# A change to a kernel

A Trainium2 kernel in raw Bass. Each change is traced through the code before it is run; then its result is given, and at the end why.

## The inputs

From the reference program:

~~~python
kernel_name = 'mk_adaln_d1_jaxref_r8_2fb051'
~~~

The reference program's inputs, by name, type and shape:

~~~text
L0_attn_x: float32 [4, 1024, 128]
L0_attn_Wq: float32 [128, 128]
L0_attn_bq: float32 [128]
L0_attn_Wk: float32 [128, 128]
L0_attn_bk: float32 [128]
L0_attn_Wv: float32 [128, 128]
L0_attn_bv: float32 [128]
L0_attn_Wo: float32 [128, 128]
L0_attn_bo: float32 [128]
L0_ffn_wqkv: float32 [2, 128, 1536]
L0_ffn_q_scale: float32 [2, 64]
L0_ffn_k_scale: float32 [2, 64]
L0_ffn_wo: float32 [2, 512, 128]
L0_ffn_ln_g: float32 [2, 128]
L0_ffn_ln_b: float32 [2, 128]
L0_ffn_w1: float32 [2, 128, 682]
L0_ffn_b1: float32 [2, 682]
L0_ffn_w2: float32 [2, 341, 128]
L0_ffn_b2: float32 [2, 128]
L0_c: float32 [4, 128]
L0_wmod: float32 [128, 768]
~~~

## The kernel

This version passes the check below. Parts that the changes do not touch are left out, as marked.

~~~python
from contextlib import ExitStack
from itertools import chain
import numpy as np
import concourse.bass as bass
from concourse import mybir
F32 = mybir.dt.float32
BF16 = mybir.dt.bfloat16
ALU = mybir.AluOpType
ACT = mybir.ActivationFunctionType
AX = mybir.AxisListType
P = 128
B, N, D = 4, 1024, 128
H, HD = 16, 8
TOK = B * N
CH = 512
NCH = TOK // CH
TPC = CH // P
TPB = N // P
GH = 4
# ... lines 20 to 23 left out
SROWS = HD * len(QROWS)
MROWS = 3
HROWS = SROWS + MROWS
HALF = P // 2
VW = 2 * HD
ATT_SCALE = float(1.0 / np.sqrt(np.float32(HD)))
EPS = 1e-5
LH, LD = 8, 64
INNER = LH * LD
WINDOW = 64
HID = 341
HCH = ((0, 128), (128, 128), (256, HID - 256))
DEPTH = 2
TILES = DEPTH * B * TPB
CHUNKS = DEPTH * NCH
LAYER = TILES // DEPTH
V_RING = 5
QK_SCALE = 8.0
ROOT_HALF = float(np.sqrt(0.5))
NORM_SHIFT = 16
# ... lines 44 to 49 left out
        for par in range(2):
# ... lines 51 to 60 left out
def prep_phase(nc, t, dram):
    with ExitStack() as ctx:
        def sb(name, shape, dt=F32):
            return ctx.enter_context(nc.sbuf_tensor(name, shape, dt))
        def sem(name):
            return ctx.enter_context(nc.semaphore(name))
# ... lines 67 to 104 left out
        v_kept = sem("v_kept")
# ... lines 106 to 179 left out
        def _(dve):
# ... lines 181 to 185 left out
            nc.vector.tensor_tensor(silu_c[:, :], t["c_t"][:, :], c_rec[:, :], ALU.mult).then_inc(silu_step, 1)
# ... lines 187 to 194 left out
            for s in (1, 4):
                nc.vector.tensor_scalar(mod[:, s, :], mod[:, s, :], 1.0, None, ALU.add).then_inc(mod_step, 1)
# ... lines 197 to 205 left out
            for n, s in enumerate((2, 5)):
                nc.vector.scalar_tensor_tensor(out=mod[:, s, :], in0=gate_sign[:, n], scalar=-1.0,
                                               in1=gate_abs[:, n], op0=ALU.add, op1=ALU.mult).then_inc(mod_step, 1)
# ... lines 209 to 216 left out
            def batch(b, last):
                for i in range(2):
# ... lines 219 to 222 left out
                    nc.vector.tensor_scalar(h_mod[:, i], h_mod[:, i], mod[:, 1, bass.ds(b, 1)],
                                            mod[:, 0, bass.ds(b, 1)], ALU.mult, ALU.add).then_inc(h_ready, 1)
                if not last:
                    keep_x(b + 1)
                for i in range(2):
                    dve.wait_ge(v_ready, 2 * b + (i + 1))
                    nc.vector.tensor_copy(t["v_all"][:, bass.ds((2 * b + i) * TPC, TPC), :],
                                          bank_cv[i][:, :].rearrange("p (t f) -> p t f", t=TPC)).then_inc(v_kept, 1)
                    for w, bank in enumerate((bank_q[i], bank_vk[i])):
                        dve.wait_ge(high_ready, 4 * b + (2 * i + w + 1))
                        dve.wait_ge(low_ready, 4 * b + (2 * i + w + 1))
                        nc.vector.scalar_tensor_tensor(out=rest[:, i, w], in0=bank[:, :],
                                                       scalar=t["bias4"][:, w:w + 1],
                                                       in1=t["qk_parts"][:, w, 0, bass.ds((2 * b + i) * CH, CH)],
                                                       op0=ALU.add, op1=ALU.subtract).then_inc(rest_ready, 1)
# ... lines 238 to 242 left out
        def _(pe):
# ... lines 244 to 251 left out
            def turn_x(b):
                for i in range(2):
                    pe.wait_ge(x_loaded[i], 16 * b + 16)
                    for k in range(TPC):
                        mm = nc.tensor.transpose(bank_x[i][:, k * P:(k + 1) * P], x_tok[:, i, k, :],
                                                 t["identity"][:, :])
                    mm.then_inc(x_turned, 1)
            def batch(b, first=False, last=False):
                for i in range(2):
                    pe.wait_ge(x_kept, 2 * b + (i + 1))
                    if not first:
                        pe.wait_ge(v_kept, 2 * b + (i - 1))
                    nc.tensor.matmul(bank_cv[i][:, :], t["center"][:, :], t["x_t"][:, bass.ds((2 * b + i) * CH, CH)],
                                     start=True, stop=True).then_inc(centred, 1)
# ... lines 266 to 269 left out
                    nc.tensor.matmul(bank_vk[i][:, :], t["mean"][:, :], rstd[:, i], start=True, stop=True
                                     ).then_inc(var_ready, 1)
                if not last:
                    turn_x(b + 1)
                for i in range(2):
                    pe.wait_ge(h_ready, 2 * b + (i + 1))
                    pe.wait_ge(rstd_ready, 2 * b + (i + 1))
                    for k in range(TPC):
                        mm = nc.tensor.matmul(bank_cv[i][:, k * P:(k + 1) * P], h_mod[:, i, k * P:(k + 1) * P],
                                              t["wv"][:, :], start=True, stop=True)
                    mm.then_inc(v_ready, 1)
# ... lines 281 to 289 left out
def attention_phase(nc, t, dram):
    KT = N // P
# ... lines 292 to 304 left out
    with ExitStack() as ctx:
        def sb(name, shape, dt=F32):
            return ctx.enter_context(nc.sbuf_tensor(name, shape, dt))
        def sem(name):
            return ctx.enter_context(nc.semaphore(name))
# ... lines 310 to 316 left out
        ps_max = [ctx.enter_context(nc.psum_tensor(f"ps_max{i}", [P, 2, CH], F32)) for i in range(2)]
        ps_score = [ctx.enter_context(nc.psum_tensor(f"ps_score{i}", [P, CH], F32)) for i in range(BANKS)]
        ps_out = ctx.enter_context(nc.psum_tensor("ps_out", [P, CH], F32))
# ... lines 320 to 337 left out
        def slot_at(n, i, final):
            c, at = n // KT, GH * (n % KT) + i
# ... lines 340 to 355 left out
        for c, (at, n) in enumerate(HCH):
# ... lines 357 to 365 left out
        def _(sp):
# ... lines 367 to 370 left out
            def place_rows(g, j, c):
# ... lines 372 to 375 left out
                for h in range(GH):
                    at = HALF * (h % 2) + SROWS
# ... lines 378 to 405 left out
        def _(pool):
# ... lines 407 to 411 left out
            def negative_parts(g, c):
# ... lines 413 to 417 left out
                nc.gpsimd.tensor_tensor(max_rest[:, c], row_max[:, c], high, ALU.add).then_inc(part_step, 1)
# ... lines 419 to 421 left out
                nc.gpsimd.tensor_tensor(max_rest[:, c], max_rest[:, c], mid, ALU.add).then_inc(part_step, 1)
# ... lines 423 to 453 left out
        def _(act):
# ... lines 455 to 458 left out
            def keep_out(g, c):
                act.wait_ge(values_done, BLOCKS * g + (KT * (c + 1) + RING))
                act.wait_ge(out_placed[c], OUT_INC * g + 1)
                nc.scalar.activation(head_out[:, c], ps_out[:, :], ACT.Copy).then_inc(out_kept, 1)
            def keep_rows(g, c, count):
                act.wait_ge(bank_ready, count)
                act.wait_ge(rows_placed[c], ROWS_INC * g + 1)
                nc.scalar.activation(max_rows[:, c, :], ps_score[TURN % BANKS][0:GH * MROWS, 0:CH // 2].bitcast(BF16),
                                     ACT.Copy).then_inc(bank_read, 1)
            def batch(b, first=False, last=False):
                for j in range(NG):
                    g = NG * b + j
                    final = last and j == NG - 1
                    for n in range(BLOCKS):
                        act.wait_ge(values_done, BLOCKS * g + (n + 1))
                        for i, h in enumerate(HEADS):
# ... lines 475 to 479 left out
                            nc.scalar.activation(probs[:, n % RING, h], ps_score[slot % BANKS][:, :], ACT.Exp,
                                                 scale=ATT_SCALE).then_inc(bank_read, 1)
# ... lines 482 to 490 left out
        def _(dve):
# ... lines 492 to 494 left out
            def first_pass(g):
                for c in range(2):
                    for k in range(POS):
                        q, pair, par = tile_at(k)
# ... lines 499 to 515 left out
        def _(pe):
            def first_pass(g, j, b, begin, end, first=False):
                for c in range(2):
                    for k in range(POS):
# ... lines 520 to 525 left out
                        q, pair, par = tile_at(k)
                        q += c * QT
                        rows = slice(HALF * par, HALF * par + SROWS)
                        for half in range(2):
                            if half:
                                yield
                            mm = nc.tensor.matmul(ps_max[k % 2][:, half, :],
# ... lines 533 to 535 left out
                        mm.then_inc(max_scores, 1)
                        yield
            def turn_rows(g, c, count=None):
# ... lines 539 to 541 left out
                for q in range(QT):
                    mm = nc.tensor.transpose(
                        ps_score[TURN % BANKS][0:GH * MROWS, 0:CH // 2].bitcast(BF16)[:, q * P:(q + 1) * P],
                        max_parts[:, c, q].rearrange("p h k -> p (h k)"), t["identity_bf"][:, :])
                mm.then_inc(bank_ready, 1)
            def scores(g, j, n, i, final, first):
                h = HEADS[i]
                pair, par = h // 2, h % 2
# ... lines 550 to 558 left out
            def values(g, j, n, final=False):
# ... lines 560 to 563 left out
                for h in range(GH):
                    mm = nc.tensor.matmul(ps_out[32 * h:32 * h + VW, :], t["v_slots"][:, j, k, h, :],
                                          probs[:, n % RING, h], start=(k == 0), stop=(k == KT - 1))
                mm.then_inc(values_done, 1)
# ... lines 568 to 600 left out
def finish_attention_phase(nc, t, dram):
    with ExitStack() as ctx:
        def sb(name, shape, dt=F32):
            return ctx.enter_context(nc.sbuf_tensor(name, shape, dt))
        def sem(name):
            return ctx.enter_context(nc.semaphore(name))
# ... lines 607 to 665 left out
        def _(act):
            nc.scalar.preload_act_table_set(TABLE_SET)
            act.wait_ge(ga_ready, 1)
            for first, second, third in slots():
                if second is not None:
# ... lines 671 to 674 left out
                    nc.scalar.activation(gated[:, i], bank_attn[i][:, :], ACT.Identity,
                                         scale=minus_ga[:, n // 2:n // 2 + 1], bias=t["ga_bias"][:, n // 2:n // 2 + 1]
                                         ).then_inc(gated_ready, 1)
                if first is not None:
# ... lines 679 to 683 left out
                    nc.scalar.activation(inverse[:, i], denom[:, b, cols], ACT.Ln).then_inc(den_logged, 1)
                    act.wait_ge(den_logged, n + 1)
                    nc.scalar.activation(inverse[:, i], inverse[:, i], ACT.Exp, scale=-1.0).then_inc(guessed, 1)
                if third is not None:
# ... lines 688 to 694 left out
                    nc.scalar.activation(rstd[:, i], rstd[:, i], ACT.Exp, scale=-0.5).then_inc(rstd_ready, 1)
                if second is not None:
# ... lines 697 to 700 left out
                    nc.scalar.activation(squares[:, i], bank_c[i][:, :], ACT.Square).then_inc(squared, 1)
        @block.vector
        def _(dve):
            nc.vector.tensor_scalar(minus_ga[:, :], t["mod"][:, 2, :], -1.0, None, ALU.mult).then_inc(ga_ready, 1)
            for first, second, third in slots():
# ... lines 706 to 721 left out
                if third is not None:
                    n, i = third, third % 2
                    b, at = n // 2, 1 + i * CH
# ... lines 725 to 728 left out
                    nc.vector.tensor_scalar(t["xa"][:, b, at:at + CH], normed[:, i], t["mod"][:, 4, b:b + 1],
                                            t["mod"][:, 3, b:b + 1], ALU.mult, ALU.add).then_inc(input_ready, 1)
# ... lines 731 to 745 left out
                    nc.tensor.matmul(bank_var[i][:, :], t["mean"][:, :], squares[:, i], start=True, stop=True
                                     ).then_inc(var_ready, 1)
# ... lines 748 to 752 left out
                    nc.tensor.matmul(bank_c[i][:, :], t["center"][:, :], t["x_t"][:, n * CH:(n + 1) * CH],
                                     start=True, stop=True).then_inc(centred, 1)
def after(engine, sem, count):
    if not (isinstance(count, int) and count <= 0):
        engine.wait_ge(sem, count)
def transformer_phase(nc, t, out):
    with ExitStack() as ctx:
        def sb(name, shape, dt=F32):
            return ctx.enter_context(nc.sbuf_tensor(name, shape, dt))
        def sem(name):
            return ctx.enter_context(nc.semaphore(name))
        wqkv, wout, w1, w2, b1, b2, ln_g, ln_b, table, masks = (t[name] for name in (
            "wqkv", "wout", "w1", "w2", "b1", "b2", "ln_g", "ln_b", "table", "masks"))
        shifted = sb("shifted", [P, 2, CH])
        squares = sb("f_squares", [P, 2 * INNER])
        norms = sb("norms", [P, 2, 2 * LH])
        clipped = sb("clipped", [P, 2, 2 * LH])
        log_norm = sb("log_norm", [P, 2, 2 * LH])
        inv_norm = sb("inv_norm", [P, 2, 2 * LH])
        norm_bias = sb("norm_bias", [P, 1])
        unit = sb("unit", [P, 2, 2 * INNER])
        turn_sin = sb("turn_sin", [P, 2 * INNER])
        turned = sb("turned", [P, 2, 2 * INNER])
        q_t = sb("q_t", [P, 2, 4, P])
        k_t = sb("k_t", [P, 4, WINDOW + N])
        v_aug = sb("v_aug", [P, V_RING, LH, LD + 1])
        v_mix = sb("v_mix", [P, V_RING, LH, LD + 1])
        top = sb("top", [P, 2, LH])
        probs = sb("f_probs", [P, 2, LH, P])
        probs_t = sb("probs_t", [P, 2, LH, P])
        inv_sum = sb("inv_sum", [P, 2, LH])
# ... lines 784 to 790 stand in the diff
        hidden = sb("hidden", [P, 3, CH])
# ... lines 792 to 799 stand in the diff
        turn_done = sem("turn_done")
        sim_done = sem("sim_done")
        probs_turned = sem("probs_turned")
        values_done = sem("f_values_done")
        heads_turned = sem("heads_turned")
        squared = sem("f_squared")
        normed_in = sem("normed_in")
# ... lines 807 to 813 left out
        turn_kept = sem("turn_kept")
        v_kept = sem("f_v_kept")
        v_mixed = [sem(f"v_mixed{i}") for i in range(2)]
        top_ready = sem("top_ready")
        sim_shifted = sem("sim_shifted")
        exp_ready = sem("exp_ready")
        probs_kept = sem("probs_kept")
        inv_sum_ready = sem("inv_sum_ready")
        heads_ready = sem("heads_ready")
        heads_kept = sem("heads_kept")
        shift_ready = [sem(f"shift_ready{i}") for i in range(2)]
# ... lines 825 to 831 stand in the diff
        mid_rstd_ready = sem("mid_rstd_ready")
        mid_half_ready = sem("mid_half_ready")
        mid_step = sem("mid_step")
        mid_normed = sem("mid_normed")
        mid_h_ready = sem("mid_h_ready")
        gate_done = sem("gate_done")
        gate_kept = sem("gate_kept")
        gelu_ready = sem("gelu_ready")
        linear_done = sem("linear_done")
        hidden_ready = sem("hidden_ready")
# ... lines 842 to 847 left out
        block = ctx.enter_context(nc.Block())
        def tile(s, offset):
            return s - offset if 0 <= s - offset < TILES else None
        def chunk(s, offset):
            c, late = divmod(s - offset, TPC)
            return c if late == 0 and 0 <= c < CHUNKS else None
        def place(c):
            l, rest = divmod(c, NCH)
            b, par = divmod(rest, 2)
            return l, b, par, 1 + par * CH
        def layer_buffers(l):
            return (t["xa"], t["xb"]) if l == 0 else (t["xb"], t["xa"])
        def own_rows(n):
            return shifted[:, (n // TPC) % 2, (n % TPC) * P:(n % TPC + 1) * P]
# ... lines 862 to 868 left out
        def _(sp):
            def shift(c):
                l, b, par, at = place(c)
# ... lines 872 to 880 left out
            for n in range(TILES):
                if n % TPC == 1 and n // TPC + 1 < CHUNKS:
                    shift(n // TPC + 1)
                i, ahead = n % V_RING, (n + 1) % V_RING
                sp.wait_ge(v_kept, n + 1)
                after(sp, values_done, n + 2 - V_RING)
                after(sp, v_mixed[n % 2], 32 * (n // 2))
                for dst, src in ((v_mix[0:64, ahead], v_aug[64:P, i]), (v_mix[64:P, i], v_aug[0:64, i])):
# ... lines 889 to 892 left out
                             ).then_inc(stored[m % 2], 16)
            for i in range(2):
                sp.wait_ge(stored[i], 16 * (NCH // 2))
        @block.tensor
        def _(pe):
            def project_v(n):
# ... lines 899 to 907 stand in the diff
                for w in range(2):
                    mm = nc.tensor.matmul(ps_qk[:, w * INNER:(w + 1) * INNER], own_rows(n),
                                          wqkv[:, n // LAYER, w * INNER:(w + 1) * INNER], start=True, stop=True)
                mm.then_inc(qk_done, 1)
# ... lines 912 to 917 stand in the diff
                mm.then_inc(turn_done, 1)
            def similarity(n):
                i = n % TPB
                pe.wait_ge(turn_kept, n + 1)
                after(pe, heads_ready, n - 1)
                for win in range(2):
                    for bank in range(2):
                        at = slice(64 * bank, 64 * bank + 64)
                        mask = masks[at, 1 if i == 0 and win == 0 else 0, :]
                        nc.tensor.matmul(ps_sim[64 * win:64 * win + 64, bank, :], t["identity_bf"][at, at],
                                         mask.rearrange("p (a k) -> p a k", a=1).broadcast_to((64, 4, P)),
                                         start=True, stop=False, skip_group_check=True)
                for h in range(LH):
                    at = slice(64 * (h % 2), 64 * (h % 2) + 64)
                    for win in range(2):
                        first = P * i + WINDOW * win
                        mm = nc.tensor.matmul(ps_sim[64 * win:64 * win + 64, h % 2, (h // 2) * P:(h // 2 + 1) * P],
                                              q_t[at, n % 2, h // 2, 64 * win:64 * win + 64],
                                              k_t[at, h // 2, first:first + P],
                                              start=False, stop=True, skip_group_check=True)
                mm.then_inc(sim_done, 1)
# ... lines 939 to 945 stand in the diff
                                             t["identity"][:, :])
                mm.then_inc(probs_turned, 1)
            def weigh_values(n):
                i = n % V_RING
                pe.wait_ge(probs_kept, n + 1)
                after(pe, v_mixed[(n - 1) % 2], 32 * ((n - 1) // 2 + 1))
                pe.wait_ge(v_mixed[n % 2], 32 * (n // 2 + 1))
                pe.wait_ge(sim_shifted, min(n + 2, TILES))
                if n + 1 >= TILES:
                    pe.wait_ge(heads_ready, n)
                for h in range(LH):
                    out = ps_sim[:, h // 4, (h % 4) * (LD + 1):(h % 4 + 1) * (LD + 1)]
                    nc.tensor.matmul(out[0:64], probs_t[:, n % 2, h, 0:64], v_mix[:, i, h, :],
                                     start=True, stop=True)
                    mm = nc.tensor.matmul(out[64:P], probs_t[:, n % 2, h, 64:P], v_aug[:, i, h, :],
                                          start=True, stop=True)
# ... lines 962 to 972 stand in the diff
                l = place(c)[0]
# ... lines 974 to 1011 stand in the diff
                pe.wait_ge(total_ready, m + 1)
                if m == 0:
                    pe.wait_ge(unit_ready, TILES)
                after(pe, o_kept, m - 1)
                for k in range(TPC):
# ... lines 1017 to 1058 stand in the diff
                turn_rows(m)
        @block.scalar
        def _(act):
# ... lines 1062 to 1068 stand in the diff
                after(act, normed_in, n)
                nc.scalar.activation(squares[:, :], ps_qk[:, :], ACT.Square).then_inc(squared, 1)
            def invert_norms(n):
                act.wait_ge(clipped_ready, n + 1)
                nc.scalar.activation(log_norm[:, n % 2, :], clipped[:, n % 2, :], ACT.Ln,
                                     scale=float(2 ** NORM_SHIFT)).then_inc(log_ready, 1)
                act.wait_ge(log_ready, n + 1)
                after(act, unit_ready, n - 1)
                nc.scalar.activation(inv_norm[:, n % 2, :], log_norm[:, n % 2, :], ACT.Exp, scale=-0.5,
                                     bias=norm_bias[:, :]).then_inc(inv_norm_ready, 1)
            def keep_qk(n):
                i = n % TPB
                act.wait_ge(turn_done, n + 1)
                after(act, sim_done, n - 1)
                src = ps_turn[:, :].rearrange("p (w a k) -> p w a k", w=2, a=4)
                nc.scalar.activation(k_t[:, :, WINDOW + P * i:WINDOW + P * (i + 1)], src[:, 1], ACT.Copy)
                nc.scalar.activation(q_t[:, n % 2], src[:, 0], ACT.Copy).then_inc(turn_kept, 1)
            def exponentials(n):
                act.wait_ge(sim_shifted, n + 1)
                flat = probs[:, n % 2].rearrange("p h k -> p (h k)")
                nc.scalar.activation(flat, flat, ACT.Exp, scale=QK_SCALE).then_inc(exp_ready, 1)
            def keep_probs(n):
                act.wait_ge(probs_turned, n + 1)
                after(act, values_done, n - 1)
                nc.scalar.activation(probs_t[:, n % 2].rearrange("p h k -> p (h k)"), ps_turn[:, :], ACT.Copy
                                     ).then_inc(probs_kept, 1)
            def keep_heads(n):
# ... lines 1096 to 1109 stand in the diff
                act.wait_ge(mid_rstd_ready, c + 1)
                nc.scalar.activation(mid_half[:, :], mid_sq[:, :], ACT.Square, scale=ROOT_HALF).then_inc(mid_half_ready, 1)
            def scale_mid(c):
# ... lines 1113 to 1126 stand in the diff
                act.wait_ge(gate_kept, 3 * c + 3)
                nc.scalar.activation(hidden[:, 0:2, :], hidden[:, 0:2, :], ACT.Gelu).then_inc(gelu_ready, 1)
                nc.scalar.activation(hidden[0:width, 2, :], hidden[0:width, 2, :], ACT.Gelu).then_inc(gelu_ready, 1)
                nc.scalar.preload_act_table_set(TABLE_SET)
            def keep_rows(m):
                act.wait_ge(o_turned, m + 1)
                if m == 0:
                    act.wait_ge(rotated, TILES)
# ... lines 1135 to 1169 stand in the diff
                keep_rows(m)
        @block.vector
        def _(dve):
            def sum_norms(n):
                dve.wait_ge(squared, n + 1)
                nc.vector.tensor_reduce(norms[:, n % 2, :], squares[:, :].rearrange("p (h d) -> p h d", d=LD),
                                        AX.X, ALU.add).then_inc(normed_in, 1)
                dve.wait_ge(normed_in, n + 1)
                after(dve, log_ready, n - 1)
                nc.vector.tensor_scalar(clipped[:, n % 2, :], norms[:, n % 2, :], 1e-24, None, ALU.max
                                        ).then_inc(clipped_ready, 1)
            def unit_qk(n):
                dve.wait_ge(inv_norm_ready, n + 1)
                guess, step = inv_norm[:, n % 2, :], norms[:, n % 2, :]
                nc.vector.scalar_tensor_tensor(out=step, in0=guess, scalar=-0.5, in1=guess,
                                               op0=ALU.mult, op1=ALU.mult).then_inc(norm_step, 1)
                dve.wait_ge(norm_step, 3 * n + 1)
                nc.vector.tensor_tensor(step, step, clipped[:, n % 2, :], ALU.mult).then_inc(norm_step, 1)
                dve.wait_ge(norm_step, 3 * n + 2)
                nc.vector.scalar_tensor_tensor(out=guess, in0=step, scalar=1.5, in1=guess,
                                               op0=ALU.add, op1=ALU.mult).then_inc(norm_step, 1)
                dve.wait_ge(norm_step, 3 * n + 3)
                after(dve, rotated, n - 1)
                nc.vector.tensor_tensor(
                    unit[:, n % 2, :].rearrange("p (h d) -> p h d", d=LD),
                    ps_qk[:, :].rearrange("p (h d) -> p h d", d=LD),
                    guess.rearrange("p (h a) -> p h a", a=1).broadcast_to((P, 2 * LH, LD)),
                    ALU.mult).then_inc(unit_ready, 1)
            def shift_sims(n):
                dve.wait_ge(sim_done, n + 1)
                sims = ps_sim[:, :, :].rearrange("p a (h k) -> p h a k", k=P)
                nc.vector.tensor_reduce(top[:, n % 2, :].rearrange("p (h a) -> p h a", a=2), sims, AX.X, ALU.max
                                        ).then_inc(top_ready, 1)
                dve.wait_ge(top_ready, n + 1)
                after(dve, probs_turned, n - 1)
                nc.vector.tensor_tensor(probs[:, n % 2].rearrange("p (h a) k -> p h a k", a=2), sims,
                                        top[:, n % 2, :].rearrange("p (h a b) -> p h a b", a=2, b=1)
                                        .broadcast_to((P, LH // 2, 2, P)), ALU.subtract).then_inc(sim_shifted, 1)
            def divide_heads(n):
                dve.wait_ge(values_done, n + 1)
                outs = ps_sim[:, :, 0:4 * (LD + 1)].rearrange("p a (h d) -> p a h d", d=LD + 1)
                share = inv_sum[:, n % 2, :].rearrange("p (a h d) -> p a h d", a=2, d=1)
                nc.vector.reciprocal(share, outs[:, :, :, LD:]).then_inc(inv_sum_ready, 1)
                dve.wait_ge(inv_sum_ready, n + 1)
                after(dve, heads_turned, n - 1)
                nc.vector.tensor_tensor(heads[:, n % 2, :].rearrange("p (a h d) -> p a h d", a=2, d=LD),
                                        outs[:, :, :, 0:LD], share.broadcast_to((P, 2, 4, LD)), ALU.mult
                                        ).then_inc(heads_ready, 1)
            def add_out(c):
# ... lines 1219 to 1249 stand in the diff
                l, b, par, at = place(c)
                x_res = layer_buffers(l)[1]
# ... lines 1252 to 1258 stand in the diff
            def add_gated(m):
                b, i = divmod(m, 2)
                dve.wait_ge(x_out, NCH + m + 1)
                after(dve, o_turned, m - 1)
# ... lines 1263 to 1268 stand in the diff
            nc.vector.memset(x_mid[:, 0, 0:1], 0.0).then_inc(cleared, 1)
# ... lines 1270 to 1297 stand in the diff
                add_gated(m)
        @block.gpsimd
        def _(pool):
            def rope(n):
                i, l = n % TPB, n // LAYER
                x = unit[:, n % 2, :].rearrange("p (w h d) -> p w h d", w=2, d=LD)
                cos, sin = (table[:, l, part, i].rearrange("p w (a d) -> p w a d", a=1) for part in range(2))
                a_out = turned[:, n % 2, :].rearrange("p (w h d) -> p w h d", w=2, d=LD)
                b_out = turn_sin[:, :].rearrange("p (w h d) -> p w h d", w=2, d=LD)
                pool.wait_ge(unit_ready, n + 1)
                after(pool, turn_done, n - 1)
                nc.gpsimd.tensor_tensor(a_out, x, cos.broadcast_to((P, 2, LH, LD)), ALU.mult).then_inc(rope_step, 1)
                after(pool, rotated, n)
                for half in range(2):
                    d, e = half * LD // 2, (1 - half) * LD // 2
                    nc.gpsimd.tensor_tensor(b_out[:, :, :, d:d + LD // 2], x[:, :, :, e:e + LD // 2],
                                            sin[:, :, :, d:d + LD // 2].broadcast_to((P, 2, LH, LD // 2)),
                                            ALU.mult).then_inc(rope_step, 1)
# ... lines 1316 to 1320 left out
def build(nc, dram, out):
    with ExitStack() as whole:
        t = {}
        def sb(name, shape, dt=F32, scope=whole):
            t[name] = scope.enter_context(nc.sbuf_tensor(name, shape, dt))
        sb("identity", [P, P])
        sb("identity_bf", [P, P], BF16)
        sb("center", [P, P])
        sb("mean", [P, P])
        sb("eps_col", [P, 1])
# ... lines 1331 to 1337 left out
        sb("wqkv", [D, DEPTH, 3 * INNER])
        sb("wout", [P, DEPTH, INNER // P, D])
        sb("w1", [D, DEPTH, 2 * HID])
        sb("w2", [P, DEPTH, 3, D])
        sb("b1", [P, DEPTH, 2, 3])
        sb("b2", [P, DEPTH])
        sb("ln_g", [P, DEPTH])
# ... lines 1345 to 1349 left out
        with ExitStack() as first:
# ... lines 1351 to 1357 left out
            t["low_ready"] = first.enter_context(nc.semaphore("low_ready"))
            t["parts_saved"] = first.enter_context(nc.semaphore("parts_saved"))
            t["stacked"] = [first.enter_context(nc.semaphore(f"stacked{j}")) for j in range(NG)]
# ... lines 1361 to 1375 left out
def shape_constants():
# ... lines 1377 to 1383 left out
    scale = np.tile(base[None, :] ** power[:, None], (1, 2))
# ... lines 1385 to 1391 left out
    own, before = np.where(b <= a, 0.0, -1e30), np.where(b >= a, 0.0, -1e30)
# ... lines 1393 to 1411 left out
~~~

## The check

Each version is built for the chip and then run in the instruction-level simulator with its race detector on. The run must end, and the outputs must be finite and agree with the reference within bounds. A version can fail by a data race, a semaphore race, a deadlock, NaN or inf, wrong values, a read of memory that it has not written, or a refusal by the build. The simulator fills memory that was never written with NaN and refuses most reads of bytes that still belong to an earlier tile. The race detector takes semaphore waits and drains, with what follows from them, as order. Queue order serves between TensorE's matmuls and transposes, except in the row-tile case below; on another engine it does not order a compute instruction's write after an earlier compute instruction's read, whatever the distance. It also counts as data races, when nothing orders them, two engines on one PSUM bank and 32-partition quadrant, reads included; two matmuls from different row tiles of one tiling mode into one bank and quadrant; and two Pool instructions in which different Q7 cores both read or both write the same 16 partitions, the cores being counted from each operand's start partition. A wait on an engine's compute instruction covers its earlier compute instructions. Most reads of SBUF or PSUM bytes last written under another tensor's name are refused, padding included.

## Change 1, to the kernel above

~~~diff
--- before.py
+++ after.py
@@ -784,7 +784,8 @@
         heads = sb("heads", [P, 2, INNER])
         heads_t = sb("heads_t", [P, 4, CH])
         x_mid = sb("x_mid", [P, 2, CH + 1])
-        mid_c = sb("mid_c", [P, CH])
+        mid_n = sb("mid_n", [P, CH])
+        minus_g = sb("minus_g", [P, DEPTH])
         mid_sq = sb("mid_sq", [P, CH])
         mid_half = sb("mid_half", [P, CH])
         mid_h = sb("mid_h", [P, CH])
@@ -792,8 +793,10 @@
         ps_qk = ctx.enter_context(nc.psum_tensor("ps_qk", [P, 2 * INNER], F32))
         ps_turn = ctx.enter_context(nc.psum_tensor("ps_turn", [P, 2 * INNER], F32))
         ps_sim = ctx.enter_context(nc.psum_tensor("ps_sim", [P, 2, 512], F32))
-        ps_vo = ctx.enter_context(nc.psum_tensor("ps_vo", [P, INNER], F32))
-        ps_mid = ctx.enter_context(nc.psum_tensor("ps_mid", [P, CH], F32))
+        ps_a = ctx.enter_context(nc.psum_tensor("ps_a", [P, CH], F32))
+        ps_b = ctx.enter_context(nc.psum_tensor("ps_b", [P, CH], F32))
+        ps_o, ps_v = ps_turn[:, 0:INNER], ps_turn[:, INNER:]
+        ps_gate, ps_linear = (ps_a, ps_b, ps_a), (ps_b, ps_a, ps_b)
         cleared = sem("f_cleared")
         qk_done = sem("qk_done")
         v_done = sem("v_done")
@@ -825,7 +828,6 @@
         out_projected = sem("out_projected")
         mid_ready = sem("mid_ready")
         mid_centred = sem("mid_centred")
-        mid_c_kept = sem("mid_c_kept")
         mid_squared = sem("mid_squared")
         mid_var = sem("mid_var")
         mid_logged = sem("mid_logged")
@@ -899,9 +901,8 @@
                 if n % TPC == 0:
                     c = n // TPC
                     pe.wait_ge(shift_ready[c % 2], 32 * (c // 2 + 1))
-                after(pe, v_kept, n)
-                after(pe, heads_kept, n - 4)
-                nc.tensor.matmul(ps_vo[:, :], own_rows(n), wqkv[:, n // LAYER, 2 * INNER:], start=True, stop=True
+                after(pe, turn_kept, n - 1)
+                nc.tensor.matmul(ps_v, own_rows(n), wqkv[:, n // LAYER, 2 * INNER:], start=True, stop=True
                                  ).then_inc(v_done, 1)
             def project_qk(n):
                 after(pe, unit_ready, n)
@@ -912,6 +913,7 @@
             def turn_qk(n):
                 pe.wait_ge(rotated, n + 1)
                 after(pe, probs_kept, n - 1)
+                after(pe, heads_kept, n - 2)
                 for k in range(8):
                     mm = nc.tensor.transpose(ps_turn[:, k * P:(k + 1) * P], turned[:, n % 2, k * P:(k + 1) * P],
                                              t["identity"][:, :])
@@ -939,7 +941,9 @@
             def turn_probs(n):
                 pe.wait_ge(exp_ready, n + 1)
                 pe.wait_ge(turn_kept, min(n + 2, TILES))
+                pe.wait_ge(v_kept, min(n + 4, TILES))
                 if n + 1 >= TILES:
+                    pe.wait_ge(heads_kept, n - 1)
                     pe.wait_ge(probs_kept, n)
                 for h in range(LH):
                     mm = nc.tensor.transpose(ps_turn[:, h * P:(h + 1) * P], probs[:, n % 2, h, :],
@@ -962,11 +966,11 @@
                 mm.then_inc(values_done, 1)
             def turn_heads(n):
                 pe.wait_ge(heads_ready, n + 1)
-                pe.wait_ge(v_kept, min(n + 5, TILES))
-                if n + 4 >= TILES:
+                pe.wait_ge(probs_kept, min(n + 2, TILES))
+                if n + 1 >= TILES:
                     pe.wait_ge(heads_kept, n)
                 for k in range(4):
-                    mm = nc.tensor.transpose(ps_vo[:, k * P:(k + 1) * P], heads[:, n % 2, k * P:(k + 1) * P],
+                    mm = nc.tensor.transpose(ps_o[:, k * P:(k + 1) * P], heads[:, n % 2, k * P:(k + 1) * P],
                                              t["identity"][:, :])
                 mm.then_inc(heads_turned, 1)
             def project_out(c):
@@ -974,38 +978,38 @@
                 pe.wait_ge(heads_kept, TPC * c + TPC)
                 after(pe, x_out, c)
                 for k in range(4):
-                    mm = nc.tensor.matmul(ps_mid[:, :], wout[:, l, k, :], heads_t[:, k, :],
+                    mm = nc.tensor.matmul(ps_a[:, :], wout[:, l, k, :], heads_t[:, k, :],
                                           start=(k == 0), stop=(k == 3))
                 mm.then_inc(out_projected, 1)
             def centre(c):
                 pe.wait_ge(mid_ready, c + 1)
-                nc.tensor.matmul(ps_mid[:, :], t["center"][:, :], x_mid[:, c % 2, 0:CH], start=True, stop=True
+                after(pe, hidden_ready, 3 * c)
+                nc.tensor.matmul(ps_b[:, :], t["center"][:, :], x_mid[:, c % 2, 0:CH], start=True, stop=True
                                  ).then_inc(mid_centred, 1)
             def variance(c):
                 pe.wait_ge(mid_squared, c + 1)
-                pe.wait_ge(mid_c_kept, c + 1)
-                nc.tensor.matmul(ps_mid[:, :], t["mean"][:, :], mid_sq[:, :], start=True, stop=True
+                nc.tensor.matmul(ps_a[:, :], t["mean"][:, :], mid_sq[:, :], start=True, stop=True
                                  ).then_inc(mid_var, 1)
             def gate(c, k):
                 at, width = HCH[k]
-                if k == 0:
+                if k < 2:
                     pe.wait_ge(mid_h_ready, c + 1)
                 else:
-                    pe.wait_ge(gate_kept, 3 * c + k)
-                nc.tensor.matmul(ps_mid[0:width, :], w1[:, place(c)[0], HID + at:HID + at + width], mid_h[:, :],
+                    pe.wait_ge(gate_kept, 3 * c + 1)
+                nc.tensor.matmul(ps_gate[k][0:width, :], w1[:, place(c)[0], HID + at:HID + at + width], mid_h[:, :],
                                  start=True, stop=True).then_inc(gate_done, 1)
             def linear(c, k):
                 at, width = HCH[k]
-                if k == 0:
-                    pe.wait_ge(gate_kept, 3 * c + 3)
+                if k < 2:
+                    pe.wait_ge(gate_kept, 3 * c + 2 + k)
                 else:
-                    pe.wait_ge(hidden_ready, 3 * c + k)
-                nc.tensor.matmul(ps_mid[0:width, :], w1[:, place(c)[0], at:at + width], mid_h[:, :],
+                    pe.wait_ge(hidden_ready, 3 * c + 1)
+                nc.tensor.matmul(ps_linear[k][0:width, :], w1[:, place(c)[0], at:at + width], mid_h[:, :],
                                  start=True, stop=True).then_inc(linear_done, 1)
             def project_down(c):
                 pe.wait_ge(hidden_ready, 3 * c + 3)
                 for k, (at, width) in enumerate(HCH):
-                    mm = nc.tensor.matmul(ps_mid[:, :], w2[0:width, place(c)[0], k, :], hidden[0:width, k, :],
+                    mm = nc.tensor.matmul(ps_a[:, :], w2[0:width, place(c)[0], k, :], hidden[0:width, k, :],
                                           start=(k == 0), stop=(k == 2))
                 mm.then_inc(down_done, 1)
             def turn_rows(m):
@@ -1017,42 +1021,42 @@
                     mm = nc.tensor.transpose(ps_rows[:, m % 2, k * P:(k + 1) * P], totals[:, m % 2, k * P:(k + 1) * P],
                                              t["identity"][:, :])
                 mm.then_inc(o_turned, 1)
-            pe.wait_ge(cleared, 6)
+            pe.wait_ge(cleared, 7)
             for s in SLOTS:
+                if tile(s, 2) is not None:
+                    turn_qk(tile(s, 2))
+                if chunk(s, 8) is not None:
+                    project_out(chunk(s, 8))
+                if chunk(s, 9) is not None:
+                    variance(chunk(s, 9))
+                if chunk(s, 10) is not None:
+                    gate(chunk(s, 10), 2)
+                if chunk(s, 11) is not None:
+                    linear(chunk(s, 11), 1)
+                if tile(s, 0) is not None:
+                    project_v(tile(s, 0))
+                if tile(s, 2) is not None:
+                    similarity(tile(s, 2))
                 if tile(s, 3) is not None:
                     turn_probs(tile(s, 3))
-                if chunk(s, 10) is not None:
-                    linear(chunk(s, 10), 0)
-                if tile(s, 2) is not None:
-                    similarity(tile(s, 2))
-                if chunk(s, 8) is not None:
-                    centre(chunk(s, 8))
                 if chunk(s, 11) is not None:
                     linear(chunk(s, 11), 2)
                 if tile(s, 0) is not None:
                     project_qk(tile(s, 0))
+                if chunk(s, 9) is not None:
+                    gate(chunk(s, 9), 0)
+                if chunk(s, 8) is not None:
+                    centre(chunk(s, 8))
                 if chunk(s, 11) is not None:
                     project_down(chunk(s, 11))
                 if chunk(s, 10) is not None:
-                    linear(chunk(s, 10), 1)
-                if chunk(s, 8) is not None:
-                    variance(chunk(s, 8))
-                if chunk(s, 9) is not None:
-                    gate(chunk(s, 9), 0)
+                    linear(chunk(s, 10), 0)
                 if tile(s, 4) is not None:
                     turn_heads(tile(s, 4))
                 if tile(s, 3) is not None:
                     weigh_values(tile(s, 3))
                 if chunk(s, 9) is not None:
                     gate(chunk(s, 9), 1)
-                if tile(s, 1) is not None:
-                    turn_qk(tile(s, 1))
-                if chunk(s, 9) is not None:
-                    gate(chunk(s, 9), 2)
-                if tile(s, -1) is not None:
-                    project_v(tile(s, -1))
-                if chunk(s, 7) is not None:
-                    project_out(chunk(s, 7))
                 if s > TAIL:
                     turn_rows(s - TAIL - 1)
             for m in range(SLOTS[-1] - TAIL, NCH):
@@ -1062,7 +1066,7 @@
             def keep_v(n):
                 act.wait_ge(v_done, n + 1)
                 after(act, values_done, n + 2 - V_RING)
-                nc.scalar.activation(v_aug[:, n % V_RING, :, 0:LD], ps_vo[:, :].rearrange("p (h d) -> p h d", h=LH),
+                nc.scalar.activation(v_aug[:, n % V_RING, :, 0:LD], ps_v.rearrange("p (h d) -> p h d", h=LH),
                                      ACT.Copy).then_inc(v_kept, 1)
             def square_qk(n):
                 act.wait_ge(qk_done, n + 1)
@@ -1096,14 +1100,14 @@
                 act.wait_ge(heads_turned, n + 1)
                 after(act, out_projected, n // TPC)
                 nc.scalar.activation(heads_t[:, :, (n % TPC) * P:(n % TPC + 1) * P],
-                                     ps_vo[:, :].rearrange("p (k n) -> p k n", k=4), ACT.Copy).then_inc(heads_kept, 1)
+                                     ps_o.rearrange("p (k n) -> p k n", k=4), ACT.Copy).then_inc(heads_kept, 1)
             def square_mid(c):
                 act.wait_ge(mid_centred, c + 1)
                 after(act, mid_normed, c)
-                nc.scalar.activation(mid_sq[:, :], ps_mid[:, :], ACT.Square).then_inc(mid_squared, 1)
+                nc.scalar.activation(mid_sq[:, :], ps_b[:, :], ACT.Square).then_inc(mid_squared, 1)
             def root_mid(c):
                 act.wait_ge(mid_var, c + 1)
-                nc.scalar.activation(mid_sq[:, :], ps_mid[:, :], ACT.Ln, bias=t["eps_col"][:, :]
+                nc.scalar.activation(mid_sq[:, :], ps_a[:, :], ACT.Ln, bias=t["eps_col"][:, :]
                                      ).then_inc(mid_logged, 1)
                 act.wait_ge(mid_logged, c + 1)
                 nc.scalar.activation(mid_sq[:, :], mid_sq[:, :], ACT.Exp, scale=-0.5).then_inc(mid_rstd_ready, 1)
@@ -1113,14 +1117,14 @@
                 l = place(c)[0]
                 act.wait_ge(mid_normed, c + 1)
                 after(act, linear_done, 3 * c)
-                nc.scalar.activation(mid_h[:, :], mid_c[:, :], ACT.Identity, scale=ln_g[:, l:l + 1],
+                nc.scalar.activation(mid_h[:, :], mid_n[:, :], ACT.Identity, scale=minus_g[:, l:l + 1],
                                      bias=ln_b[:, l:l + 1]).then_inc(mid_h_ready, 1)
             def keep_gate(c, k):
                 l, (at, width) = place(c)[0], HCH[k]
                 act.wait_ge(gate_done, 3 * c + k + 1)
                 if k == 0:
                     after(act, down_done, c)
-                nc.scalar.activation(hidden[0:width, k], ps_mid[0:width, :], ACT.Identity,
+                nc.scalar.activation(hidden[0:width, k], ps_gate[k][0:width, :], ACT.Identity,
                                      bias=b1[0:width, l, 1, k:k + 1]).then_inc(gate_kept, 1)
             def gelu(c):
                 width = HCH[2][1]
@@ -1135,35 +1139,35 @@
                 after(act, stored[m % 2], 16 * (m // 2))
                 nc.scalar.activation(rows[:, m % 2], ps_rows[:, m % 2], ACT.Copy).then_inc(o_kept, 1)
             nc.scalar.preload_act_table_set(TABLE_SET)
-            act.wait_ge(cleared, 6)
+            act.wait_ge(cleared, 7)
             for s in SLOTS:
                 if tile(s, 3) is not None:
                     keep_probs(tile(s, 3))
                 if tile(s, 0) is not None:
-                    keep_v(tile(s, 0))
+                    square_qk(tile(s, 0))
+                if chunk(s, 9) is not None:
+                    keep_gate(chunk(s, 9), 0)
                 if chunk(s, 8) is not None:
                     square_mid(chunk(s, 8))
-                if chunk(s, 9) is not None:
-                    scale_mid(chunk(s, 9))
-                if tile(s, 0) is not None:
-                    square_qk(tile(s, 0))
+                if tile(s, 4) is not None:
+                    keep_heads(tile(s, 4))
                 if tile(s, 2) is not None:
                     exponentials(tile(s, 2))
                 if chunk(s, 9) is not None:
-                    keep_gate(chunk(s, 9), 0)
-                if tile(s, 4) is not None:
-                    keep_heads(tile(s, 4))
+                    keep_gate(chunk(s, 9), 1)
                 if tile(s, 0) is not None:
                     invert_norms(tile(s, 0))
-                if chunk(s, 9) is not None:
-                    keep_gate(chunk(s, 9), 1)
+                if tile(s, 1) is not None:
+                    keep_qk(tile(s, 1))
                 if chunk(s, 8) is not None:
                     root_mid(chunk(s, 8))
-                if tile(s, 1) is not None:
-                    keep_qk(tile(s, 1))
+                if tile(s, -1) is not None:
+                    keep_v(tile(s, -1))
                 if chunk(s, 9) is not None:
                     keep_gate(chunk(s, 9), 2)
                     gelu(chunk(s, 9))
+                if chunk(s, 8) is not None:
+                    scale_mid(chunk(s, 8))
                 if s > TAIL:
                     keep_rows(s - TAIL - 1)
             for m in range(SLOTS[-1] - TAIL, NCH):
@@ -1219,31 +1223,27 @@
                 l, b, par, at = place(c)
                 x_in = layer_buffers(l)[0]
                 dve.wait_ge(out_projected, c + 1)
-                nc.vector.tensor_tensor(x_mid[0:64, par, 0:CH], ps_mid[0:64, :], x_in[0:64, b, at:at + CH], ALU.add)
-                nc.vector.tensor_tensor(x_mid[64:P, par, 1:CH + 1], ps_mid[64:P, :], x_in[64:P, b, at:at + CH],
+                nc.vector.tensor_tensor(x_mid[0:64, par, 0:CH], ps_a[0:64, :], x_in[0:64, b, at:at + CH], ALU.add)
+                nc.vector.tensor_tensor(x_mid[64:P, par, 1:CH + 1], ps_a[64:P, :], x_in[64:P, b, at:at + CH],
                                         ALU.add).then_inc(mid_ready, 1)
                 if par == 0:
                     dve.wait_ge(mid_ready, c + 1)
                     nc.vector.tensor_copy(x_mid[64:P, 1, 0:1], x_mid[64:P, 0, CH:CH + 1])
-            def keep_centred(c):
-                dve.wait_ge(mid_centred, c + 1)
-                dve.wait_ge(mid_squared, c + 1)
-                after(dve, mid_h_ready, c)
-                nc.vector.tensor_scalar(mid_c[:, :], ps_mid[:, :], -1.0, None, ALU.mult).then_inc(mid_c_kept, 1)
             def norm_mid(c):
                 dve.wait_ge(mid_half_ready, c + 1)
-                nc.vector.scalar_tensor_tensor(out=ps_mid[:, :], in0=ps_mid[:, :], scalar=EPS, in1=mid_half[:, :],
+                nc.vector.scalar_tensor_tensor(out=ps_a[:, :], in0=ps_a[:, :], scalar=EPS, in1=mid_half[:, :],
                                                op0=ALU.add, op1=ALU.mult).then_inc(mid_step, 1)
                 dve.wait_ge(mid_step, 2 * c + 1)
-                nc.vector.scalar_tensor_tensor(out=ps_mid[:, :], in0=ps_mid[:, :], scalar=1.5, in1=mid_sq[:, :],
+                after(dve, mid_h_ready, c)
+                nc.vector.scalar_tensor_tensor(out=mid_n[:, :], in0=ps_a[:, :], scalar=1.5, in1=mid_sq[:, :],
                                                op0=ALU.subtract, op1=ALU.mult).then_inc(mid_step, 1)
                 dve.wait_ge(mid_step, 2 * c + 2)
-                nc.vector.tensor_tensor(mid_c[:, :], mid_c[:, :], ps_mid[:, :], ALU.mult).then_inc(mid_normed, 1)
+                nc.vector.tensor_tensor(mid_n[:, :], ps_b[:, :], mid_n[:, :], ALU.mult).then_inc(mid_normed, 1)
             def gated_hidden(c, k):
                 l, (at, width) = place(c)[0], HCH[k]
                 dve.wait_ge(linear_done, 3 * c + k + 1)
                 dve.wait_ge(gelu_ready, 2 * c + 2)
-                nc.vector.scalar_tensor_tensor(out=hidden[0:width, k, :], in0=ps_mid[0:width, :],
+                nc.vector.scalar_tensor_tensor(out=hidden[0:width, k, :], in0=ps_linear[k][0:width, :],
                                                scalar=b1[0:width, l, 0, k:k + 1], in1=hidden[0:width, k, :],
                                                op0=ALU.add, op1=ALU.mult).then_inc(hidden_ready, 1)
             def add_down(c):
@@ -1252,7 +1252,7 @@
                 dve.wait_ge(down_done, c + 1)
                 for lo, first in ((0, 0), (64, 1)):
                     op = nc.vector.scalar_tensor_tensor(
-                        out=x_res[lo:lo + 64, b, at:at + CH], in0=ps_mid[lo:lo + 64, :],
+                        out=x_res[lo:lo + 64, b, at:at + CH], in0=ps_a[lo:lo + 64, :],
                         scalar=b2[lo:lo + 64, l:l + 1], in1=x_mid[lo:lo + 64, par, first:first + CH],
                         op0=ALU.add, op1=ALU.add)
                 op.then_inc(x_out, 1)
@@ -1263,6 +1263,7 @@
                 nc.vector.scalar_tensor_tensor(out=totals[:, i], in0=t["xa"][:, b, 1 + i * CH:1 + (i + 1) * CH],
                                                scalar=t["mod"][:, 5, b:b + 1], in1=t["x_t"][:, m * CH:(m + 1) * CH],
                                                op0=ALU.mult, op1=ALU.add).then_inc(total_ready, 1)
+            nc.vector.tensor_scalar(minus_g[:, :], ln_g[:, :], -1.0, None, ALU.mult).then_inc(cleared, 1)
             nc.vector.memset(v_mix[0:64, 0, :, 0:LD], 0.0).then_inc(cleared, 1)
             nc.vector.memset(k_t[:, :, 0:WINDOW], 0.0).then_inc(cleared, 1)
             nc.vector.memset(norm_bias[:, :], float(0.5 * NORM_SHIFT * np.log(2.0))).then_inc(cleared, 1)
@@ -1270,28 +1271,25 @@
             nc.vector.memset(v_mix[:, :, :, LD:LD + 1], 1.0).then_inc(cleared, 1)
             nc.vector.memset(v_aug[:, :, :, LD:LD + 1], 1.0).then_inc(cleared, 1)
             for s in SLOTS:
+                if tile(s, 4) is not None:
+                    divide_heads(tile(s, 4))
+                if tile(s, 1) is not None:
+                    unit_qk(tile(s, 1))
                 if chunk(s, 11) is not None:
+                    gated_hidden(chunk(s, 11), 1)
                     gated_hidden(chunk(s, 11), 2)
                 if chunk(s, 9) is not None:
                     norm_mid(chunk(s, 9))
+                if chunk(s, 8) is not None:
+                    add_out(chunk(s, 8))
+                if tile(s, 2) is not None:
+                    shift_sims(tile(s, 2))
                 if chunk(s, 10) is not None:
                     gated_hidden(chunk(s, 10), 0)
-                if chunk(s, 8) is not None:
-                    keep_centred(chunk(s, 8))
-                if tile(s, 2) is not None:
-                    shift_sims(tile(s, 2))
                 if tile(s, 0) is not None:
                     sum_norms(tile(s, 0))
                 if chunk(s, 11) is not None:
                     add_down(chunk(s, 11))
-                if tile(s, 3) is not None:
-                    divide_heads(tile(s, 3))
-                if tile(s, 0) is not None:
-                    unit_qk(tile(s, 0))
-                if chunk(s, 10) is not None:
-                    gated_hidden(chunk(s, 10), 1)
-                if chunk(s, 7) is not None:
-                    add_out(chunk(s, 7))
                 if s >= TAIL:
                     add_gated(s - TAIL)
             for m in range(SLOTS[-1] - TAIL + 1, NCH):
~~~

### Trace

1. Hunks in order.
- Buffers: `mid_c` becomes `mid_n`, and `minus_g` is new ([P, 2], 8 bytes per partition).
- PSUM: `ps_vo` and `ps_mid` become `ps_a` and `ps_b`. `ps_o` and `ps_v` are the halves of `ps_turn`.
- Semaphore `mid_c_kept` goes.
- `project_v` swaps its waits `v_kept, n` and `heads_kept, n - 4` for `turn_kept, n - 1`.
- `turn_qk` gains `heads_kept, n - 2`. `turn_probs` gains `v_kept` and `heads_kept`. `turn_heads` waits on `probs_kept`.
- The feed-forward matmuls move to `ps_a`/`ps_b` with new waits, and `cleared` becomes 7.
- PE, ACT and DVE slot orders change.
- ACT reads `ps_v`, `ps_o`, `ps_a`, `ps_b` and scales by `minus_g`.
- DVE loses `keep_centred`, `norm_mid` writes `mid_n`, and `minus_g` is written first.

2. Space and operands. `ps_qk`, `ps_turn` and `ps_sim` take 2 banks each, `ps_a` and `ps_b` one each: 8 banks, the same as before. `ps_turn[:, INNER:]` starts at fp32 column 512, so `ps_v` is exactly the second bank and `ps_o` the first. `tensor_tensor(mid_n, ps_b, mid_n)` has only one PSUM input, which is legal. `minus_g` is written by DVE and counted in `cleared`; there are seven such increments (`minus_g`, `v_mix`, `k_t`, `norm_bias`, `x_mid`, two ones columns) against a wait of 7. No fault.

3. Feed-forward chain, chunk 0. Slot 8: `project_out` writes `ps_a`, `add_out` reads it, and `centre` writes `ps_b` after `mid_ready` 1. Slot 9: `variance` writes `ps_a` after `mid_squared` 1; ACT squared from `ps_b`, and DVE had finished reading `ps_a` by `mid_ready`. `norm_mid` works in `ps_a` and reads `ps_b`. `gate(0,0)` into `ps_a` and `gate(0,1)` into `ps_b` both wait for `mid_h_ready` 1, which follows `mid_normed` 1, so DVE has finished both banks. `gate(0,2)` waits `gate_kept` 1, `linear(0,0)` into `ps_b` waits 2, `linear(0,1)` into `ps_a` waits 3, and `linear(0,2)` into `ps_b` waits `hidden_ready` 1. `project_down` waits 3. `centre(1)` at slot 12 waits `hidden_ready` 3. Each reader is covered.

4. Does the order of slots form a cycle? At a middle slot s, PE `turn_qk(s-2)` needs `unit_qk(s-2)` from DVE slot s-1. ACT slot s-1 then runs `keep_qk(s-2)`, `root_mid` and `keep_v(s)`, whose `v_done` comes from `project_v(s)` after `turn_kept` s-1. `turn_probs(s-3)` waits `v_kept` s+1, which is that `keep_v(s)`. `turn_heads(s-4)` waits `probs_kept` s-2, the first ACT op of slot s. `weigh_values(s-3)` waits `sim_shifted` s-1, from DVE slot s, behind `add_out` and `norm_mid`, whose producers PE issued earlier. `scale_mid` waits on `norm_mid`, which waits only on `root_mid`. No cycle appears.

5. Who protects the second bank of `ps_turn` in steady state? `project_v(n)` in slot n writes the bank that held V of tile n-1. Its wait `turn_kept` n-1 means `keep_qk(n-2)`, in ACT slot n-1. `keep_v(n-1)` is in ACT slot n-2, earlier on that queue, and a wait covers earlier ones. For n = 20: `turn_kept` 19 is `keep_qk(18)` in ACT slot 19; `keep_v(19)` sits in slot 18. `turn_qk(18)` in slot 20 writes the bank that held V(19) too; `turn_probs(16)` in slot 19 had waited `v_kept` 20. Closed for the middle.

6. First trips.
- PE slot 0 issues `project_v(0)` (wait `shift_ready`) and `project_qk(0)` (`unit_ready` 0, skipped).
- PE slot 1: `turn_qk` is absent since `tile(1, 2)` is None, and chunk work is absent.
- Next comes `project_v(1)`. `n % TPC == 1`, so there is no shift wait, and `after(pe, turn_kept, n - 1)` has count 0. `after` emits nothing when `count <= 0`.
- So `project_v(1)` writes `ps_v` with no wait at all, right behind `project_qk(0)`.
- The reader of V(0) is ACT `keep_v(0)`: `act.wait_ge(v_done, 1)`, then an activation from `ps_v`. Only its `v_kept` increment could tell PE that the read is done.
- The removed line `after(pe, v_kept, n)` waited `v_kept` 1 here; no other PE wait before `project_v(1)` touches ACT.
- The first `turn_probs`, which carries the new `v_kept` wait, is in slot 3.

7. Could the order come from elsewhere? Before slot 1, PE has waited only for `cleared` and `shift_ready[0]`; neither follows `keep_v(0)`. `project_qk(1)` waits `unit_ready` 1, but it comes after `project_v(1)`. The ACT read and the PE write therefore share the same bytes, bank and all four quadrants with nothing between them. The Trainium skill's page on PSUM says TensorE writing and ScalarE reading one bank and quadrant at once is a collision that the hardware does not arbitrate.

8. A second hole of the same kind. `turn_qk(0)` in slot 2 writes both banks after `rotated` 1. That follows `unit_qk(0)` and so `invert_norms(0)` in ACT slot 0, but `keep_v(1)` comes after `invert_norms(0)` in that slot. `probs_kept` and `heads_kept` counts are negative. V(1) may still be being read. `project_v(2)` is covered by `turn_kept` 1.

9. Tail. `turn_probs(TILES-1)` waits `heads_kept` TILES-2 and `probs_kept` TILES-1, and `turn_heads(TILES-1)` waits `heads_kept` TILES-1. These stand in for the missing turns. The bounds of `SLOTS` are in left-out lines, but the start-up holes need only slots -1 to 2, and tile -1 work already existed.

10. Weighing. The feed-forward banks, steady state and queue order hold. The start-up trip leaves `project_v(1)` unordered against `keep_v(0)` on every schedule, since no wait exists, with `turn_qk(0)` against `keep_v(1)` behind it. The forecast is a data race on the second bank of `ps_turn`.

Verdict before the run: it fails with a data race (chance of passing: 4 in 100).

### Result

The version failed with a data race.

~~~text
PsumBankConflict: PSUM bank conflict (core 0): Activation READ(ps_turn) and the earlier PE WRITE(ps_turn) both use PSUM bank 3, partitions 0-31, and nothing orders them: the earlier instruction is PE instruction #3331 and engine Activation is only synchronized with PE instructions through #3328.
Prior Instruction I-10817 :  PE Matmult out=[dt.float32@ps_turn_set+512:[[1024, 128], [1, 512]]] in=[dt.float32@wqkv_set+1024:[[3072, 128], [1, 512]], dt.float32@shifted_set+128:[[1024, 128], [1, 128]]] start_tensor_calc=True stop_tensor_calc=True tile_size=(128, 128) tile_position=(0, 0)  update:S[v_done]++1
Current Instruction I-16104 : ACT Activation wait:S[v_done]>=1 out=[dt.float32@v_aug_set:[[2600, 128], [65, 8], [1, 64]]] in=[dt.float32@ps_turn_set+512:[[1024, 128], [1, 512]], 0, 1, 0] func=ActivationFunctionType.Copy  update:S[f_v_kept]++1
~~~

## Trying a fix

Steps 6 and 7 found it: PE #3331 is `project_v(1)` and the Activation read waiting `v_done` 1 is `keep_v(0)`. Step 8's `turn_qk(0)` needs `v_kept` 2; the same slip leaves `turn_qk(1)` unordered against `keep_v(2)`. Both functions need a `v_kept` wait.

~~~diff
--- before.py
+++ after.py
@@ -902,4 +902,5 @@
                     c = n // TPC
                     pe.wait_ge(shift_ready[c % 2], 32 * (c // 2 + 1))
+                after(pe, v_kept, n)
                 after(pe, turn_kept, n - 1)
                 nc.tensor.matmul(ps_v, own_rows(n), wqkv[:, n // LAYER, 2 * INNER:], start=True, stop=True
@@ -915,4 +916,5 @@
                 after(pe, probs_kept, n - 1)
                 after(pe, heads_kept, n - 2)
+                pe.wait_ge(v_kept, min(n + 2, TILES))
                 for k in range(8):
                     mm = nc.tensor.transpose(ps_turn[:, k * P:(k + 1) * P], turned[:, n % 2, k * P:(k + 1) * P],
~~~

`project_v(n)` now follows `keep_v(n-1)`, and `turn_qk(n)` follows `keep_v(n+1)`, whose `project_v(n+1)` PE issued one slot earlier, so neither wait can block itself. The cap at TILES serves the last turn. In later slots earlier waits already imply both counts, so no new cycle is expected. A second fault in the tail or in left-out lines stays the main risk. Chance of passing: 88 in 100.

The patched version passed the check.

The pass bears out the cause and cures it: both waits are completion waits on the reads that were unordered; it was not run on a chip. In `project_v` only n = 1 needs the new wait, since `turn_qk(n-2)` already waits `v_kept` n; from `turn_qk(2)` on the other wait repeats order that `turn_probs` gave. The patch puts back one line that the change removed, `after(pe, v_kept, n)`, and takes back nothing else. The `turn_qk` line was not tested alone.

## Why change 1 failed

The deciding rule, that two engines on one bank and quadrant need an order, comes from the message and the Trainium skill's PSUM page. That page reports wrong reads and error 1004 on silicon when the accesses overlap, so a chip is exposed too. The kernel before had the `v_kept` wait in `project_v` and kept V in `ps_vo`, which it shared with `turn_heads` but not with `turn_qk`.

The trace in hindsight. The forecast was right, by the reported cause: steps 6 and 7 decided it. Three statements are false. Step 4 says that `norm_mid` waits only on `root_mid`; it also waits `mid_h_ready` c, the previous chunk's `scale_mid`, which closes no cycle. Step 9 says "the start-up holes need only slots -1 to 2"; `turn_qk(1)` in PE slot 3 is also unordered against `keep_v(2)`, which follows `invert_norms(1)` in ACT slot 1, while the `v_kept` wait of `turn_probs(0)` comes later in slot 3. Step 6 says that only the `v_kept` increment could tell PE that the read is done; a wait that follows a later ACT instruction does so too, such as `unit_ready` 1 in `project_qk(1)`, which comes too late for `project_v(1)`. Step 8's second hole is real by the code, though no run showed it alone; the patched version closes it with `v_kept` 2. In the simulator the pass also supports the bank reuse of step 3 and the absence of a cycle in step 4. This pass does not test step 5, since the new waits order the same accesses directly.

To carry over. When a direct reader-done wait is replaced by a later stage's counter with an offset, or a buffer moves into a bank that another stage also writes, run the first few tiles by hand and name for each the wait that still follows the previous read of the bank. A helper that drops counts of 0 or less gives no order there.
